# A change to a kernel

A Trainium2 kernel in raw Bass. Each change is traced through the code before it is run; then its result is given, and at the end why.

## The inputs

The reference program's inputs, by name, type and shape:

~~~text
L0_attn_x: float32 [32, 512, 256]
L0_attn_Wq: float32 [256, 256]
L0_attn_bq: float32 [256]
L0_attn_Wk: float32 [256, 256]
L0_attn_bk: float32 [256]
L0_attn_Wv: float32 [256, 256]
L0_attn_bv: float32 [256]
L0_attn_Wp: float32 [256, 256]
L0_attn_bp: float32 [256]
L0_attn_Wo: float32 [256, 256]
L0_attn_bo: float32 [256]
L0_attn_u: float32 [1, 16, 1, 16]
L0_attn_v: float32 [1, 16, 1, 16]
L0_ffn_gate_w: float32 [256, 8]
L0_ffn_w1: float32 [8, 256, 1024]
L0_ffn_w2: float32 [8, 1024, 256]
~~~

## The kernel

This version passes the check below. Parts that the changes do not touch are left out, as marked.

~~~python
from contextlib import ExitStack
import numpy as np
import concourse.bass as bass
from concourse import mybir
ALU = mybir.AluOpType
ACT = mybir.ActivationFunctionType
F32 = mybir.dt.float32
F32R = mybir.dt.float32r
BF16 = mybir.dt.bfloat16
U32 = mybir.dt.uint32
AX_X = mybir.AxisListType.X
P = 128
D = 256
DC = D // P
B = 32
S = 512
TT = S // P
H = 16
HD = D // H
NQ = 4
QH = H // NQ
GH = 2
ROWS = P // GH
COPIES = ROWS // HD
MH = P // HD
NE = 8
F = 1024
FC = F // P
CAP = 2 * S // NE
HALF = B // 2
GB = 4
# ... lines 32 to 35 left out
def wait(eng, sem, value):
    if isinstance(value, int) and value <= 0:
        return
    eng.wait_ge(sem, value)
def wait_alone(eng, sem, value):
    wait(eng, sem, value)
    if not isinstance(value, int):
        eng.nop(nofuse=True)
class Shared:
    def __init__(self, nc, ctx):
        def sb(name, words, dt=F32):
            return ctx.enter_context(nc.sbuf_tensor(name, [P, words], dt))
        self.ident = sb("ident", P)
# ... lines 49 to 59 left out
    def tokens(self):
# ... lines 61 to 76 left out
def shape_constants():
# ... lines 78 to 82 left out
    ident = np.eye(P, dtype=np.float32)
    first_row = (np.arange(2)[None, :] * HALF + np.arange(P)[:, None] // NE).astype(np.float32) * np.float32(S)
    picks_high = ((1, 1, 0, 0), (1, 0, 1, 0))
    spread = np.zeros((P, 2, 2, P), np.float32)
    for head in range(MH):
        for kind in range(2):
            for copy in range(COPIES):
                row = head % GH * ROWS + copy * HD
                spread[head * HD:(head + 1) * HD, kind, 1 - picks_high[kind][copy], row:row + HD] = np.eye(HD)
    return sinusoid, ident, first_row, spread
def attention_phase(nc, x, gate_w, w, w1, w2, consts, xn_d, xt_d, xs_d, att_d, sums_d, shared):
    sin_d, ident_d, first_row_d, spread_d = consts
    NS = 4
    PACK = P // 4
# ... lines 97 to 99 left out
    LAG = 2
    NX = 8
    NW = 4
    BH = 2 * H
    QUADS = 2 * NQ
    GROUPS = BH // GH
    NG8 = H // GH
    TILES = BH // MH
    QUERIES, KEYS = 0, 1
    ITERS = B // 2
    with ExitStack() as ctx:
        m = Memory(nc, ctx, "att")
        ident, picks, chosen = shared.ident, shared.picks, shared.chosen
        w1s, w2s = shared.weights()
        xg = shared.tokens()
        spread_at = (QH // GH * HD, QH // GH * HD + MH // GH * P + HD)
        spread_back = (QH // GH * HD, HD)
        spread = m.sb("spread", [P, spread_at[1] + MH // GH * P], F32R)
# ... lines 118 to 122 left out
        shifted = m.sb("shifted", [P, NX, TT, S])
        wst = shifted[:, 1].rearrange("p t s -> p (t s)").rearrange("p (k c n) -> p k c n", k=4, c=DC)
        sinus = shifted[:, 0].rearrange("p t s -> p (t s)")[:, 0:DC * S].rearrange("p (c s) -> p c s", c=DC)
        flat = shifted[:, :, :, :].rearrange("p k t s -> p (k t s)")
# ... lines 127 to 137 left out
        kd = m.sb("kd", [P, 2, S], F32R)
        val = m.sb("val", [P, 2, TT, H, HD + 1])
        xo = shared.ring[:, :].rearrange("p (k t c) -> p k t c", k=NW, t=TT)
        mn = m.sb("mn", [P, NX, TT])
        pt = m.sb("pt", [P, TT, S])
        osb = m.sb("osb", [P, 2, QH, P])
        rows = shared.gathered[:, DC * S:(DC + 2) * S].rearrange("p (h s) -> p h s", h=2)
        best = m.sb("best", [P, 2, CAP])
        first_row = m.sb("first_row", [P, 2])
        scores_t = pt[:, 0:2]
        probs = pt[:, 2:4].rearrange("p h (t r) -> p h t r", t=TT)
        small = osb[:, :, :, :].rearrange("p k h t -> p (k h t)")
        top, den, inv = (small[:, k * P:(k + 1) * P] for k in range(3))
        gw = small[:, 3 * P:3 * P + DC * (2 * PACK - NE)].rearrange("p (c n) -> p c n", c=DC)
        stats = small[:, 4 * P:4 * P + NS * TT * 6].rearrange("p (n t k) -> p n t k", n=NS, t=TT)
        mv = small[:, 5 * P:5 * P + NS * TT * 2].rearrange("p (n t k) -> p n t k", n=NS, t=TT)
        sd = small[:, 6 * P:6 * P + NS * TT].rearrange("p (n t) -> p n t", n=NS)
        rstd = small[:, 6 * P + NS * TT:6 * P + 2 * NS * TT].rearrange("p (n t) -> p n t", n=NS)
        eps = small[:, 7 * P:7 * P + 1]
        where = chosen[:, :].bitcast(U32).rearrange("p (h r) -> p h r", h=2)
        token = picks[:, :].bitcast(F32).rearrange("p (h r) -> p h r", h=2)
# ... lines 159 to 164 stand in the diff
        qn_k = qn[:, 1]
        op = m.ps("op", [P, S])
        mp = m.ps("mp", [P, S])
        bias_k, bias_p = vectors[:, 1], vectors[:, 2]
        gate_in = m.sem("gate_in")
        padded = m.sem("padded")
        spread_zero = m.sem("spread_zero")
        eps_set = m.sem("eps_set")
        x_in = [m.sem(f"x_in{s}") for s in range(NS)]
        stat = m.sem("stat")
        aggr = m.sem("aggr")
        root = m.sem("root")
        recip = m.sem("recip")
        normed = m.sem("normed")
        turned = m.sem("turned")
        copied = m.sem("copied")
        scored = m.sem("scored")
        kept = m.sem("kept")
        xn_stored = [m.sem(f"xn_stored{s}") for s in range(NS)]
        xt_stored = [m.sem(f"xt_stored{s}") for s in range(NS)]
        by_token = m.sem("by_token")
# ... lines 186 to 228 left out
        x_written = [m.sem(f"x_written{k}") for k in range(NX)]
        x_shifted = [m.sem(f"x_shifted{k}") for k in range(NX)]
# ... lines 231 to 233 left out
        t_full = m.sem("t_full")
        t_out_dve = m.sem("t_out_dve")
        t_out_act = m.sem("t_out_act")
# ... lines 237 to 239 left out
        def even_group(kk, last):
            g = kk // GH + 1
            return g if kk % GH == 0 and not (last and g >= GROUPS) else None
        def odd_group(kk, last):
            g = (kk + 7) // GH
            return g if kk % GH == 1 and not (last and g >= GROUPS) else None
        def query_tile(kk, last):
            t = (kk + 3) // MH + 1
            return t if kk % MH == 5 and not (last and t >= TILES) else None
        def key_tile(kk, last):
            t = (kk - 3) // MH + 1
            return t if kk % MH == 3 and not (last and t >= TILES) else None
        def values_at(kk, last):
            half = {9: 0, H - 1: 1}.get(kk % H)
            return (kk // H + 1, half) if half is not None and not (last and kk // H + 1 >= 2) else None
        def picks_at(i, kk):
            n = i * BH + kk
# ... lines 257 to 259 left out
        def of_slot(kk):
            return kk % NX, kk // NX
        def of_head(kk):
            j = kk % GH
            return slice(j * ROWS, (j + 1) * ROWS)
        with nc.Block() as block:
            @block.sync
            def _(sp):
# ... lines 268 to 279 left out
                sp.dma_start(ident[:, :], ident_d).then_inc(gate_in, 16)
# ... lines 281 to 286 left out
                for kind in range(2):
                    for k in range(MH // GH):
                        rows = slice(k * GH * HD, (k + 1) * GH * HD)
                        at = spread_at[kind] + k * P
                        sp.dma_start(spread[rows, at:at + P].bitcast(F32), spread_d[rows, kind, 0]).then_inc(const_in, 16)
# ... lines 292 to 308 left out
                def write_x(i, kk):
                    slot, turn = of_slot(kk)
                    wait_alone(sp, x_shifted[slot], (i * (BH // NX) + turn) * 16)
                    for half in range(2):
                        rows = slice(2 * half, 2 * half + 2)
                        wait_alone(sp, x_out, (i * BH + kk) * 2 + half + 1)
                        sp.dma_start(xs_d[slot].rearrange("(p t c) -> p t c", t=TT, c=S + 1)[:, rows], xo[:, kk % NW, rows]).then_inc(x_written[slot], 16)
                def store_o(i, q):
                    wait_alone(sp, o_out, i * QUADS + q + 1)
                    at = bass.ds(i * 2 + q // NQ, 1)
                    dst = att_d[at].rearrange("o (q h v) t -> (o q) v h t", q=NQ, h=QH)
                    for t in range(TT):
                        sp.dma_start(dst[q % NQ, :, :, t * P:(t + 1) * P], osb[32 * t:32 * t + HD, q % 2]).then_inc(o_stored[q % 2], 16)
                    for t in range(TT):
                        row = 32 * t + HD
                        sp.dma_start(sums_d[at].rearrange("o (q h) t -> (o q) h t", q=NQ)[q % NQ:q % NQ + 1, :, t * P:(t + 1) * P],
# ... lines 325 to 330 left out
                def body(i):
                    first = isinstance(i, int) and i == 0
                    last = isinstance(i, int) and i == ITERS - 1
                    for kk in range(BH):
                        if not (last and kk + LEAD - 1 >= BH):
# ... lines 336 to 340 left out
                        if last and kk == BH - 2:
                            for k in range(NX):
                                sp.wait_ge(x_written[k], B * H // NX * 32)
                            load_first(sp, w1, 0, w1s).then_inc(shared.w1_in, 16)
                            load_second(sp, w2, 0, w2s).then_inc(shared.w2_in, 16)
                for i in range(ITERS):
                    body(i)
                store_o(ITERS - 1, QUADS - 2)
                store_o(ITERS - 1, QUADS - 1)
# ... lines 350 to 352 left out
            def _(pool):
                pool.memset(spread[:, :].bitcast(F32), 0.0).then_inc(spread_zero, 1)
                pool.memset(val[:, :, :, :, :], 0.0).then_inc(ones_set, 1)
                wait_alone(pool, ones_set, 1)
                pool.memset(val[:, :, :, :, HD:HD + 1], 1.0).then_inc(ones_set, 1)
# ... lines 358 to 362 left out
                def split_queries(v, k, spread_full, high, low):
                    wait_alone(pool, spread_full, v * (MH // GH))
                    pool.tensor_copy(by_tile(qc[:, k, 0]), in_order(qn[:, k])).then_inc(high, 1)
                    wait_alone(pool, high, v + 1)
                    pool.tensor_tensor(by_tile(qc[:, k, 1]), in_order(qn[:, k]), by_tile(qc[:, k, 0].bitcast(F32)),
                                       ALU.subtract).then_inc(low, 1)
                def with_v(i, t):
                    v = i * TILES + t
                    wait_alone(pool, q_kept, v * 2 + 2)
                    split_queries(v, 1, qv_full, qv_high, qv_low)
                def with_u(i, t):
                    v = i * TILES + t
                    wait_alone(pool, q_kept, v * 2 + 2)
                    split_queries(v, 0, qu_full, qu_high, qu_low)
                def keys(i, t):
                    v = i * TILES + t
                    wait_alone(pool, k_kept, v + 1)
                    wait_alone(pool, kd_full, v * (MH // GH))
                    pool.tensor_copy(kc[:, 0], qn_k).then_inc(k_high, 1)
                    wait_alone(pool, k_high, v + 1)
                    pool.tensor_tensor(kc[:, 1], qn_k, kc[:, 0].bitcast(F32), ALU.subtract).then_inc(k_low, 1)
                def split_xt(b, s):
                    wait_alone(pool, xt_in, (b + 1) * 16)
                    wait_alone(pool, q_full, (b - 1) * (H // MH))
                    wait_alone(pool, k_full, (b - 1) * (H // MH))
                    wait_alone(pool, v_full, (b - 1) * 2)
                    pool.tensor_copy(xt[:, s, 0], xf[:, :, :]).then_inc(xt_high, 1)
                    wait_alone(pool, xt_high, b + 1)
                    pool.tensor_tensor(xt[:, s, 1], xf[:, :, :], xt[:, s, 0].bitcast(F32), ALU.subtract).then_inc(xt_low, 1)
# ... lines 392 to 398 stand in the diff
                pool.wait_ge(p_out_act, NG8 // 2)
                with_v(0, 0)
                keys(0, 0)
                with_u(0, 0)
                pool.wait_ge(p_low, DC)
                pool.wait_ge(w_low, 1)
                read_x(0, 0)
                for n in range(NS):
                    pool.wait_ge(xn_stored[n], 16 * (B // NS))
                    pool.wait_ge(xt_stored[n], 16 * (B // NS))
                read_x(0, 1)
                read_x(0, 2)
                with_v(0, 1)
                split_xt(1, 1)
                def body(i):
                    last = isinstance(i, int) and i == ITERS - 1
                    for kk in range(BH):
                        t = kk // MH + 1
                        if not (last and kk + LEAD - 2 >= BH):
                            read_x(i, kk + LEAD - 2)
                        if kk % MH == 4 and not (last and t >= TILES):
                            keys(i, t)
                        if kk % MH == 5 and not (last and t >= TILES):
                            with_u(i, t)
                        if kk % MH == 6 and t % 2 and not last:
                            split_xt(i * 2 + 2 + t // 2, t // 2)
                        if kk % MH == MH - 1 and not (last and t + 1 >= TILES):
                            with_v(i, t + 1)
                for i in range(ITERS):
# ... lines 428 to 437 left out
            def _(act):
# ... lines 439 to 442 left out
                def copy_turned(b):
                    act.wait_ge(turned, b + 1)
                    wait(act, xt_stored[b % NS], b // NS * 16)
                    wait(act, scored, b - NS + 1)
                    act.activation(xts[:, b % NS].rearrange("p c (q t) -> p c q t", t=TT),
                                   quad[:, b % 2].rearrange("p c (t q) -> p c q t", t=TT), ACT.Copy).then_inc(copied, 1)
# ... lines 449 to 451 left out
                def keep_queries(i, t):
                    v = i * TILES + t
                    act.wait_ge(q_full, v + 1)
                    wait(act, qu_low, v)
                    wait(act, qv_low, v)
                    wait(act, k_low, v)
# ... lines 458 to 464 left out
                for b in range(B):
# ... lines 466 to 472 left out
                    if b == 5:
                        act.activation(wqkv[:, 0], wst[:, 0:3], ACT.Copy).then_inc(w_high, 1)
                    if 6 <= b < 6 + NG8 // 2:
                        g = 2 * (b - 6) + 1
                        act.wait_ge(p_spread, g + 1)
                        act.activation(pos[:, g], op[:, :], ACT.Copy).then_inc(p_out_act, 1)
                    if b == 22:
                        act.wait_ge(biased, 2)
                        keep_queries(0, 0)
                    if b == 25:
                        keep_keys(0, 0)
                copy_turned(B - 1)
                def x_evacuate(i, kk, half):
                    if half == 0 and not (isinstance(i, int) and i * BH + kk < NW):
                        slot, turn = of_slot(kk - NW)
                        act.wait_ge(x_written[slot], (i * (BH // NX) + turn + 1) * 32)
                    act.wait_ge(x_full, (i * BH + kk) * 2 + half + 1)
                    act.activation(xo[:, kk % NW, 2 * half:2 * half + 2, 1:S + 1], xp[:, :, :], ACT.Copy).then_inc(x_out, 1)
                def exponential(i, kk, t):
                    act.wait_ge(added, (i * BH + kk) * TT + t + 1)
                    act.activation(shifted[:, kk % NX, t], shifted[:, kk % NX, t], ACT.Exp, bias=mn[:, kk % NX, t:t + 1],
# ... lines 494 to 502 stand in the diff
                    wait(act, o_stored[q % 2], (u - q % 2) * (TT * 16))
                    act.activation(osb[:, q % 2].rearrange("p h t -> p (h t)"), op[:, :], ACT.Copy).then_inc(o_out, 1)
                act.wait_ge(edge_set, 1)
                for k in range(LEAD - 1):
                    x_evacuate(0, k, 0)
                    x_evacuate(0, k, 1)
                    if k == 0:
                        act.wait_ge(scored, B)
                        act.activation(scores_t, tp[:, :, :], ACT.Copy).then_inc(kept, 1)
                act.wait_ge(step, 2)
                act.activation(p3, p3, ACT.Exp).then_inc(exped, 1)
                x_evacuate(0, LEAD - 1, 0)
                x_evacuate(0, LEAD - 1, 1)
                keep_queries(0, 1)
                exponential(0, 0, 0)
                def body(i):
                    first = isinstance(i, int) and i == 0
                    last = isinstance(i, int) and i == ITERS - 1
                    for kk in range(BH):
                        positions = not (last and kk + LEAD >= BH)
                        queries = query_tile(kk - 1, last) if kk else None
                        keys = key_tile(kk - 1, last) if kk else None
# ... lines 525 to 529 left out
                        if keys is not None:
                            keep_keys(i, keys)
# ... lines 532 to 538 left out
                        if not (first and kk < LAG):
                            t_evacuate(i, kk - LAG)
                        if kk % QH == 2 and not (first and kk < QH):
                            o_evacuate(i, kk // QH - 1)
                for i in range(ITERS):
                    body(i)
                for t in range(1, TT):
                    exponential(ITERS, -1, t)
                for k in range(LAG):
                    t_evacuate(ITERS, k - LAG)
                o_evacuate(ITERS - 1, QUADS - 1)
            @block.vector
            def _(dve):
# ... lines 552 to 560 left out
                def normalise(b):
# ... lines 562 to 565 left out
                    wait(dve, xn_stored[k], b // NS * 16)
                    wait(dve, turned, b - NS + 1)
                    for t in range(TT):
                        ins = dve.tensor_scalar(xn[:, k, t], xin[:, k, t], mv[:, k, t, 0:1], rstd[:, k, t:t + 1], ALU.subtract, ALU.mult)
                    ins.then_inc(normed, 1)
# ... lines 571 to 574 left out
                def qv_evacuate(i, g):
                    v = i * GROUPS + g
                    dve.wait_ge(qv_full, v + 1)
                    wait(dve, x_full, (v - 1) * GH * 2)
                    dve.tensor_copy(qv[:, g % 2], mp[:, :]).then_inc(qv_out, 1)
                def qu_evacuate(i, g):
                    v = i * GROUPS + g
                    dve.wait_ge(qu_full, v + 1)
                    wait(dve, s_full, (v - 1) * GH * TT)
                    dve.tensor_copy(qu[:, g % 2], mp[:, :]).then_inc(qu_out, 1)
                def kd_evacuate(i, g):
                    v = i * GROUPS + g
                    dve.wait_ge(kd_full, v + 1)
                    wait(dve, s_full, (v - 1) * GH * TT)
                    dve.tensor_copy(kd[:, g % 2], mp[:, :]).then_inc(kd_out, 1)
                def stage_v(i, bb, half):
                    b = i * 2 + bb
                    dve.wait_ge(v_full, b * 2 + half + 1)
                    wait(dve, o_full, (b - 1) * H)
                    dve.tensor_tensor(val[:, bb % 2, 2 * half:2 * half + 2, :, 0:HD],
                                      mp[:, :].rearrange("p (t h v) -> p t h v", t=2, h=H),
                                      bv[:, :].rearrange("p (h v) -> p h v", h=H).unsqueeze(1).to_broadcast([P, 2, H, HD]),
                                      ALU.add).then_inc(v_ready, 1)
                def add(i, kk, t):
                    n = i * BH + kk
                    if t == 0:
                        slot, turn = of_slot(kk)
                        wait_alone(dve, x_shifted[slot], (i * (BH // NX) + turn + 1) * 16)
                    wait_alone(dve, s_full, n * TT + t + 1)
                    dve.tensor_tensor_reduce(out=shifted[:, kk % NX, t], in0=sp_[:, t % 2], in1=shifted[:, kk % NX, t], scale=-0.25,
                                             scalar=-NEG, op0=ALU.add, op1=ALU.min,
# ... lines 606 to 615 stand in the diff
                    wait(dve, taken[h], 3 * k + j // 2)
                    if j < 2:
                        dve.max(best[:, h, eight], rows[:, h]).then_inc(taken[h], 1)
                    elif j < 4:
                        dve.max_index(where[:, h, eight], best[:, h, eight], rows[:, h]).then_inc(taken[h], 1)
                    else:
                        dve.match_replace(rows[:, h], best[:, h, eight], rows[:, h], -1.0).then_inc(taken[h], 1)
                def list_tokens():
                    for h in range(2):
                        dve.wait_ge(taken[h], 3 * (CAP // 8))
                        dve.tensor_copy(token[:, h], where[:, h]).then_inc(listed, 1)
                    for h in range(2):
                        dve.wait_ge(listed, h + 1)
                        dve.tensor_scalar(token[:, h], token[:, h], first_row[:, h:h + 1], None, ALU.add).then_inc(listed, 1)
                def keep_lists():
                    dve.wait_ge(back, 1)
                    dve.tensor_copy(picks[:, :], mp[:, 0:2 * P]).then_inc(picked, 1)
                    dve.tensor_copy(chosen[:, :], mp[:, 2 * P:4 * P]).then_inc(picked, 1)
                statistics(0)
                for b in range(B):
                    if b + 1 < B:
# ... lines 637 to 677 left out
                dve.tensor_copy(rows[:, :, :], tp[:, :, :]).then_inc(row, 1)
                dve.wait_ge(row, 1)
                def body(i):
                    first = isinstance(i, int) and i == 0
                    last = isinstance(i, int) and i == ITERS - 1
                    for kk in range(BH):
                        even, odd = even_group(kk, last), odd_group(kk, last)
                        values = values_at(kk, last)
                        turning = not (first and kk < LAG)
                        add(i, kk, 1)
                        add(i, kk, 2)
                        if turning:
                            t_evacuate(i, kk - LAG, 0)
                            t_evacuate(i, kk - LAG, 1)
# ... lines 692 to 696 left out
                        if not (last and kk == BH - 1):
                            add(i, kk + 1, 0)
                        if turning:
                            t_evacuate(i, kk - LAG, 2)
# ... lines 701 to 711 left out
                for i in range(ITERS):
                    body(i)
                for k in range(LAG):
                    for t in range(TT - 1):
                        t_evacuate(ITERS, k - LAG, t)
            @block.tensor
            def _(pe):
                def turn_batch(b):
                    pe.wait_ge(normed, b + 1)
                    wait(pe, copied, b - 1)
                    for c in range(DC):
                        for t in range(TT):
                            ins = pe.transpose(quad[:, b % 2, c, t * P:(t + 1) * P], xn[:, b % NS, t, c * P:(c + 1) * P], ident[:, :])
                    ins.then_inc(turned, 1)
                def score(b):
                    pe.wait_ge(copied, b + 1)
                    group, v = b // 4, b % 4
                    of_group = slice(group % 4 * PACK, (group % 4 + 1) * PACK)
                    for c in range(DC):
                        ins = pe.matmul(tp[of_group, group // 4, :], gw[:, c, PACK - NE - v * NE:2 * PACK - NE - v * NE],
                                        xts[:, b % NS, c, :], start=(v == 0 and c == 0), stop=(v == 3 and c == DC - 1))
                    ins.then_inc(scored, 1)
                def project_positions(c):
                    for k in range(DC):
                        ins = pe.matmul((mp, op)[c][:, :], wst[:, 3, k, c * P:(c + 1) * P], sinus[:, k, :], start=(k == 0), stop=(k == DC - 1))
# ... lines 737 to 745 stand in the diff
                    else:
                        wait(pe, p_out_dve, g // 2)
                    c = g * GH // MH
                    spread_out((mp, op)[g % 2][:, :], KEYS, g, qc[:, c, 0], qc[:, c, 1]).then_inc(p_spread, 1)
                def project(k, t, sem):
                    s = t // DC % 2
                    for n, (wi, xi) in enumerate(SPLITS):
                        for c in range(DC):
                            ins = pe.matmul(mp[:, :], wqkv[:, wi, k, c, t % DC * P:(t % DC + 1) * P], xt[:, s, xi, c, :],
                                            start=(n == 0 and c == 0), stop=(n == 2 and c == DC - 1))
                    ins.then_inc(sem, 1)
                def project_q(i, t):
                    pe.wait_ge(xt_low, i * 2 + t // DC + 1)
                    project(0, t, q_full)
                def project_k(i, t):
                    project(1, t, k_full)
                def project_v(i, bb, half):
                    s = bb % 2
                    for t in range(2):
                        tok = (2 * half + t) * P
                        for n, (wi, xi) in enumerate(SPLITS):
                            for c in range(DC):
                                ins = pe.matmul(mp[:, t * D:(t + 1) * D], xt[:, s, xi, c, tok:tok + P], wqkv[:, wi, 2, c, :],
                                                start=(n == 0 and c == 0), stop=(n == 2 and c == DC - 1))
                    ins.then_inc(v_full, 1)
                def spread_qv(i, g):
                    v = i * TILES + g // (MH // GH)
# ... lines 773 to 775 left out
                def spread_qu(i, g):
                    v = i * TILES + g // (MH // GH)
# ... lines 778 to 780 left out
                def spread_kd(i, g):
                    t = g // (MH // GH)
# ... lines 783 to 785 left out
                def odd_done(i, kk, last):
                    v_done = i * 4 + 2 + 2 * ((kk + 1) // H) + (1 if (kk + 1) % H > 9 else 0)
                    if kk % MH == 5 and query_tile(kk, last) is not None:
                        pe.wait_ge(q_kept, (i * TILES + query_tile(kk, last) + 1) * 2)
                    elif kk % MH == 3 and key_tile(kk, last) is not None:
# ... lines 791 to 797 left out
                def position(i, kk, t):
                    n = i * BH + kk
                    if t == 0:
                        pe.wait_ge(qv_out, i * GROUPS + kk // GH + 1)
                    if t % 2 == 0:
                        wait(pe, x_out, n * 2 + t // 2)
                    rows = of_head(kk)
                    ins = pe.matmul(xp[:, t % 2, :], qv[rows, kk // GH % 2, t * P:(t + 1) * P], pos[rows, kk // GH % NG8, :], start=True, stop=True)
                    if t % 2:
                        ins.then_inc(x_full, 1)
                def content(i, kk, t):
                    n = i * BH + kk
                    if t == 0:
                        pe.wait_ge(qu_out, i * GROUPS + kk // GH + 1)
                        pe.wait_ge(kd_out, i * GROUPS + kk // GH + 1)
                    wait(pe, added, n * TT + t - 1)
                    rows = of_head(kk)
                    pe.matmul(sp_[:, t % 2, :], qu[rows, kk // GH % 2, t * P:(t + 1) * P], kd[rows, kk // GH % 2, :],
                              start=True, stop=True).then_inc(s_full, 1)
                def scores(i, kk, half, last):
                    for t in (2 * half, 2 * half + 1):
                        ck, ct = (kk, t + 1) if t < TT - 1 else (kk + 1, 0)
                        if not (last and ck >= BH):
                            content(i, ck, ct)
                        if not (last and kk + LEAD >= BH):
                            position(i, kk + LEAD, t)
                def turn(i, kk, c):
                    n = i * BH + kk
                    pe.wait_ge(exp_done, (n + 1) * TT)
                    if c == 1:
                        wait(pe, t_out_act, n)
# ... lines 829 to 836 stand in the diff
                    if kk % QH == 0:
                        wait(pe, o_out, i * QUADS + kk // QH)
                    for c in range(TT):
                        if c < TT - 1:
                            pe.wait_ge(t_out_dve, n * (TT - 1) + c + 1)
                        else:
                            pe.wait_ge(t_out_act, n + 1)
                        for t in range(TT):
                            ins = pe.matmul(op[32 * t:32 * t + HD + 1, kk % QH * P:(kk % QH + 1) * P], val[:, kk // H % 2, c, kk % H, :],
                                            pt[:, c, t * P:(t + 1) * P], start=(c == 0), stop=(c == TT - 1))
                    ins.then_inc(o_full, 1)
                pe.wait_ge(gate_in, 32)
                for b in range(B):
                    turn_batch(b)
                    if b:
                        score(b - 1)
                    if b == 2:
                        pe.wait_ge(const_in, 16 * CONST_LOADS)
                    if b in (2, 3):
                        project_positions(b - 2)
                    if 6 <= b < 6 + NG8 // 2:
                        pe.wait_ge(p_low, DC)
                        spread_positions(2 * (b - 6))
                        spread_positions(2 * (b - 6) + 1)
                    if b == 14:
                        pe.wait_ge(w_low, 1)
                        pe.wait_ge(xt_low, 1)
                        pe.wait_ge(p_out_dve, NG8 // 2)
                        project_v(0, 0, 0)
                    if b == 17:
# ... lines 867 to 893 left out
                for h in range(2):
                    for t in range(TT):
                        ins = pe.transpose(gate[:, h, t], scores_t[:, h, t * P:(t + 1) * P], ident[:, :])
                ins.then_inc(by_token, 1)
# ... lines 898 to 902 left out
                spread_qu(0, 0)
                pe.wait_ge(qu_out, 1)
                project_q(0, 1)
                pe.wait_ge(step, 2)
                content(0, 0, 0)
                pe.wait_ge(step, 5)
                for h in range(2):
                    for t in range(TT):
                        ins = pe.transpose(tp[:, h, t * P:(t + 1) * P], probs[:, h, t], ident[:, :])
                ins.then_inc(by_expert, 1)
                pe.wait_ge(q_kept, 4)
                pe.wait_ge(row, 1)
                def body(i):
                    first = isinstance(i, int) and i == 0
                    last = isinstance(i, int) and i == ITERS - 1
                    for kk in range(BH):
                        even, odd = even_group(kk, last), odd_group(kk, last)
                        values = values_at(kk, last)
                        turning = not (first and kk < LAG)
                        scores(i, kk, 0, last)
                        if not (first and kk < LAG + 1):
                            times_values(i, kk - LAG - 1)
                        if turning:
                            turn(i, kk - LAG, 0)
                            turn(i, kk - LAG, 1)
                        if even is not None:
                            if not (first and kk == 0):
                                odd_done(i, kk - 1, last)
                            if kk and odd_group(kk - 1, last) is None:
                                pe.wait_ge(qu_out, i * GROUPS + even)
                            spread_kd(i, even)
                        if odd is not None:
                            pe.wait_ge(qu_out, i * GROUPS + even_group(kk - 1, last) + 1)
                            spread_qv(i, odd)
                        scores(i, kk, 1, last)
                        if turning:
                            turn(i, kk - LAG, 2)
                            turn(i, kk - LAG, 3)
                        if even is not None:
                            pe.wait_ge(kd_out, i * GROUPS + even + 1)
                            spread_qu(i, even)
                        if odd is not None:
                            pe.wait_ge(qv_out, i * GROUPS + odd + 1)
                        if query_tile(kk, last) is not None:
                            project_q(i, query_tile(kk, last))
                        if key_tile(kk, last) is not None:
                            project_k(i, key_tile(kk, last))
                        if values:
                            project_v(i, *values)
                        if lists_at(i, kk):
                            pe.wait_ge(listed, 4)
                            for h in range(2):
                                pe.transpose(mp[:, h * P:(h + 1) * P], token[:, h], ident[:, :])
                                ins = pe.transpose(mp[:, (2 + h) * P:(3 + h) * P], best[:, h], ident[:, :])
                            ins.then_inc(back, 1)
                for i in range(ITERS):
                    body(i)
                times_values(ITERS, -LAG - 1)
                for k in range(LAG):
                    for t in range(TT):
                        turn(ITERS, k - LAG, t)
                    times_values(ITERS, k - LAG)
CONST_LOADS = 2 + 2 * (P // HD // GH) + 4 + 5 + 1
def ffn_phase(nc, x, Wo, bo, w1, w2, xn_d, shared, ffn_d, att_d, sums_d, inv_d, mid_d, out):
    MIX = 1
    with ExitStack() as ctx:
        m = Memory(nc, ctx, "ffn")
        ident = shared.ident
        picks = shared.picks[:, :].rearrange("p (b e) -> p b e", e=NE)
        probs = shared.chosen[:, :].rearrange("p (b e) -> p b e", e=NE)
        w1s, w2s = shared.weights()
        rest = shared.ring[:, DC * F + FC * D:]
        ys = rest[:, 0:2 * GB * D].rearrange("p (s k d) -> p s k d", s=2, k=GB)
        zero = rest[:, 2 * GB * D:2 * GB * D + TT * D]
        hf = rest[:, 2 * GB * D + TT * D:2 * GB * D + TT * D + 2 * S].rearrange("p (k s) -> p k s", k=2)
        xg = shared.tokens()
        w1_in, w2_in, x_in = shared.w1_in, shared.w2_in, shared.x_in
        w1p = m.sb("w1p", [P, 2, DC, F], F32R)
        w2p = m.sb("w2p", [P, 2, FC, D], F32R)
        xp = m.sb("xp", [P, 2, 2, DC, GB * CAP], F32R)
        hp = m.sb("hp", [P, 2, 2, FC, S], F32R)
        sums = m.sb("sums", [P, B * H * S // P])
        wo = m.sb("wo", [P, DC, D])
        bob = m.sb("bob", [P, D])
        heads = m.sb("heads", [P, 2 * 2, DC, S])
        tokens = m.sb("tokens", [P, 2 * 2, TT, D])
        yb = m.sb("yb", [P, 2, TT, D], BF16)
        att, inv = heads[:, 0:2], heads[:, 2:4]
        xi, mid = tokens[:, 0:2], tokens[:, 2:4]
# ... lines 992 to 1027 left out
        def result(g, k):
            if g % 2 == 0:
                return tokens[:, k]
# ... lines 1031 to 1037 left out
        with nc.Block() as block:
            @block.sync
            def _(sp):
# ... lines 1041 to 1048 left out
                for g in range(NG):
                    rows = ffn_d[g * GB * S:(g + 1) * GB * S].rearrange("(p k r) d -> p k (r d)", p=P, r=TT)
                    sp.dma_start(rows, zero.unsqueeze(1).to_broadcast([P, GB * S // P // TT, TT * D])).then_inc(zeroed[g], 16)
# ... lines 1052 to 1057 left out
                def load_mid(b, s):
                    wait_alone(sp, a_full, b - 1)
                    sp.dma_start(att[:, s], att_d[bass.ds(b, 1)].rearrange("o (c p) t -> p (o c) t", p=P)).then_inc(m_in[s], 16)
                    for c in range(DC):
                        of_c = inv_d[bass.ds(b, 1), c * (H // DC):(c + 1) * (H // DC)]
                        sp.dma_start(inv[:, s, c], of_c.rearrange("o h t -> (o h) t").unsqueeze(1).to_broadcast([H // DC, HD, S])
# ... lines 1064 to 1069 left out
                def load_mids(g):
# ... lines 1071 to 1073 left out
                    wait(sp, stored[g % 2], g // 2 * GB * 16)
                    for k in range(GB):
                        sp.dma_start(result(g, k), mid_d[g * GB + k].rearrange("(p t) d -> p t d", p=P)).then_inc(t_in[g % 2], 16)
                def load_sums(g):
                    sp.wait_ge(y_stored[g % 2], ((NE - 1) * NG // 2 + g // 2 + 1) * GB * 16)
                    for k in range(GB):
                        b = g * GB + k
                        wait(sp, rounded, (g - 1) * GB + k + 1)
# ... lines 1082 to 1147 left out
            def _(act):
                def split_w1(e, f):
                    wait(act, up_full, (e * NG - 1) * FC + f + 1)
                    act.wait_ge(w1_in, (e + 1) * 16)
                    cols = slice(f * P, (f + 1) * P)
                    act.activation(w1p[:, 0, :, cols], w1s[:, :, cols], ACT.Copy).then_inc(w1_high, 1)
                def split_w2(e, half):
                    wait(act, (y_half, y_full)[half], e * NG * GB)
                    act.wait_ge(w2_in, (e + 1) * 16)
                    rows = slice(half * FC // 2, (half + 1) * FC // 2)
                    act.activation(w2p[:, 0, rows], w2s[:, rows, :], ACT.Copy).then_inc(w2_high, 1)
                def split_x(e, g):
                    t = e * NG + g
                    act.wait_ge(x_turned, t + 1)
                    wait(act, up_full, (t - 1) * FC)
                    act.activation(xp[:, g % 2, 0], tx[:, :, :], ACT.Copy).then_inc(x_high, 1)
                def round_sum(g, k):
                    b = g * GB + k
                    act.wait_ge(r_in[k], (g + 1) * 16)
                    wait(act, summed, b - 1)
                    act.activation(yb[:, k % 2], ysum[:, k], ACT.Copy).then_inc(rounded, 1)
                def body(e, mixing=False):
                    last = isinstance(e, int) and e == NE - 1
                    for g in range(NG):
                        t = e * NG + g
                        for f in range(FC):
                            act.wait_ge(up_full, t * FC + f + 1)
                            if f == 0:
                                wait(act, y_full, (t - 1) * GB)
                            act.activation(hp[:, g % 2, 0, f], up[:, f % 4], ACT.Gelu_apprx_tanh).then_inc(h_high, 1)
                            wait(act, h_low, t * FC + f - 1)
# ... lines 1179 to 1195 left out
            def _(dve):
# ... lines 1197 to 1200 left out
                def y_evacuate(e, g, k):
                    t = e * NG + g
                    dve.wait_ge(y_full, t * GB + k + 1)
                    if k == 0:
                        wait(dve, y_stored[g % 2], (e * (NG // 2) + g // 2) * (GB * 16))
                    prob = probs[:, g % NG * GB + k, bass.ds(e + g // NG, 1)]
                    dve.tensor_scalar(ys[:, g % 2, k], yp[:, k % 2, 0:D], prob, None, ALU.mult).then_inc(y_out, 1)
                def split_w1(e, f):
                    dve.wait_ge(w1_high, e * FC + f + 1)
                    cols = slice(f * P, (f + 1) * P)
                    dve.tensor_tensor(w1p[:, 1, :, cols], w1s[:, :, cols], w1p[:, 0, :, cols].bitcast(F32), ALU.subtract).then_inc(w1_low, 1)
                def split_w2(e, half):
                    dve.wait_ge(w2_high, e * 2 + half + 1)
                    rows = slice(half * FC // 2, (half + 1) * FC // 2)
                    dve.tensor_tensor(w2p[:, 1, rows], w2s[:, rows, :], w2p[:, 0, rows].bitcast(F32), ALU.subtract).then_inc(w2_low, 1)
                def mid_evacuate(b, s):
                    dve.wait_ge(biased, b + 1)
                    dve.wait_ge(a_full, b + 1)
                    wait(dve, m_stored[s], (b // 2) * 16 if isinstance(b, int) else (b - s) * 8)
# ... lines 1220 to 1259 left out
            def _(pe):
                def down(e, g, k, half):
                    t = e * NG + g
                    if half == 0:
                        if k == 0:
                            pe.wait_ge(h_low, (t + 1) * FC)
                        wait(pe, y_out, t * GB + k - 1)
                    if k == 0:
                        pe.wait_ge(w2_low, e * 2 + half + (1 if g >= 0 else -1))
                    for f in range(4 * half, 4 * half + 4):
                        for s, (hi, wi) in enumerate(SPLITS):
                            ins = pe.matmul(yp[:, k % 2, 0:D], hp[:, g % 2, hi, f, k * CAP:(k + 1) * CAP], w2p[:, wi, f, :],
                                            start=(f == 0 and s == 0), stop=(f == FC - 1 and s == 2))
                    ins.then_inc((y_half, y_full)[half], 1)
                def times_wo(e, g, b):
                    pe.wait_ge(divided, b + 1)
                    pe.wait_ge(x_low, e * NG + g + 2)
                    for t in range(TT):
                        for c in range(DC):
                            ins = pe.matmul(ap[:, t], att[:, g % 2, c, t * P:(t + 1) * P], wo[:, c], start=(c == 0), stop=(c == DC - 1))
                    ins.then_inc(a_full, 1)
                def turn(e, g, after_mix=None):
                    t = e * NG + g
                    pe.wait_ge(x_in[g % 2], (e * (NG // 2) + g // 2 + 1) * (GB * 16))
                    wait(pe, x_low, t)
                    if after_mix is not None:
                        wait(pe, m_out, after_mix + 1)
                    for c in range(DC):
                        for k in range(GB):
                            ins = pe.transpose(tx[:, c, k * CAP:(k + 1) * CAP], xg[:, g % 2, k, c * P:(c + 1) * P], ident[:, :])
                    ins.then_inc(x_turned, 1)
                def body(e, mixing=False):
# ... lines 1292 to 1295 left out
                    for g in range(NG):
                        t = e * NG + g
                        pe.wait_ge(x_low, t + 1)
                        for f in range(FC):
                            if g == 0:
                                pe.wait_ge(w1_low, e * FC + f + 1)
                            wait(pe, h_full, t * FC + f - 3)
                            for s, (wi, xi) in enumerate(SPLITS):
                                for c in range(DC):
                                    ins = pe.matmul(up[:, f % 4, :], w1p[:, wi, c, f * P:(f + 1) * P], xp[:, g % 2, xi, c, :],
                                                    start=(s == 0 and c == 0), stop=(s == 2 and c == DC - 1))
                            ins.then_inc(up_full, 1)
                            if f == 1 and not (last and g == NG - 1):
                                turn(e, g + 1, (e - MIX) * NG + g - 1 if mix_at(e, mixing) else None)
# ... lines 1310 to 1313 left out
                turn(0, 0)
# ... lines 1315 to 1318 left out
def build(nc, x, Wq, bq, Wk, bk, Wv, bv, Wp, bp, Wo, bo, u, v, gate_w, w1, w2, out):
    names = ("sinusoid", "ident", "first_row", "spread")
# ... lines 1321 to 1323 left out
    ffn_d = nc.dram_tensor("ffn_d", [B * S, D], F32).ap()
# ... lines 1325 to 1331 left out
    with ExitStack() as ctx:
        shared = Shared(nc, ctx)
        attention_phase(nc, x, gate_w, weights, w1, w2, (c["sinusoid"], c["ident"], c["first_row"], c["spread"]), xn_d, xt_d, xs_d,
# ... lines 1335 to 1357 left out
~~~

## The check

Each version is built for the chip and then run in the instruction-level simulator with its race detector on. The run must end, and the outputs must be finite and agree with the reference within bounds. A version can fail by a data race, a semaphore race, a deadlock, NaN or inf, wrong values, a read of memory that it has not written, or a refusal by the build. The simulator fills memory that was never written with NaN and refuses most reads of bytes that still belong to an earlier tile. The race detector takes semaphore waits and drains, with what follows from them, as order. Queue order serves between TensorE's matmuls and transposes, except in the row-tile case below; on another engine it does not order a compute instruction's write after an earlier compute instruction's read, whatever the distance. It also counts as data races, when nothing orders them, two engines on one PSUM bank and 32-partition quadrant, reads included; two matmuls from different row tiles of one tiling mode into one bank and quadrant; and two Pool instructions in which different Q7 cores both read or both write the same 16 partitions, the cores being counted from each operand's start partition. A wait on an engine's compute instruction covers its earlier compute instructions. Most reads of SBUF or PSUM bytes last written under another tensor's name are refused, padding included.

## Change 1, to the kernel above

~~~diff
--- before.py
+++ after.py
@@ -159,6 +159,11 @@
         quad = m.ps("quad", [P, 2, 2, S])
         xp, sp_ = quad[:, 0], quad[:, 1]
         tp = m.ps("tp", [P, 2, S])
+        halves = tp[:, :, :].rearrange("p r (c t n) -> p r c t n", c=2, t=TT)
+        def turned_half(c):
+            return halves[:, :, c].rearrange("p r t n -> p t r n")
+        def by_half(tokens):
+            return tokens.rearrange("p (t r n) -> p t r n", t=TT, r=2)
         gate = sp_.rearrange("p h (t r) -> p h t r", t=TT)
         g3 = gate.rearrange("p h t (b e) -> p (h t b) e", e=NE)
         p3 = probs.rearrange("p h t (b e) -> p (h t b) e", e=NE)
@@ -392,7 +397,7 @@
                 def read_x(i, kk):
                     slot, turn = of_slot(kk)
                     wait_alone(pool, x_written[slot], (i * (BH // NX) + turn + 1) * 32)
-                    wait_alone(pool, t_full, (i * BH + kk - NX + 1) * TT)
+                    wait_alone(pool, t_full, (i * BH + kk - NX + 1) * TT * 2)
                     pool.dma_start(shifted[:, slot], xs_d[slot][S:S + S * S].rearrange("(p t c) -> p t c", t=TT, c=S)).then_inc(x_shifted[slot], 16)
                 split_xt(0, 0)
                 pool.wait_ge(p_out_dve, NG8 // 2)
@@ -494,9 +499,9 @@
                                    scale=-1.0).then_inc(exp_done, 1)
                 def t_evacuate(i, kk):
                     n = i * BH + kk
-                    act.wait_ge(t_full, (n + 1) * TT)
+                    act.wait_ge(t_full, (n + 1) * TT * 2)
                     wait(act, o_full, n)
-                    act.activation(pt[:, TT - 1], tp[:, 1], ACT.Copy).then_inc(t_out_act, 1)
+                    act.activation(by_half(pt[:, TT - 1]), turned_half(1), ACT.Copy).then_inc(t_out_act, 1)
                 def o_evacuate(i, q):
                     u = i * QUADS + q
                     act.wait_ge(o_full, (u + 1) * QH)
@@ -606,10 +611,10 @@
                                              accum_out=mn[:, kk % NX, t:t + 1]).then_inc(added, 1)
                 def t_evacuate(i, kk, t):
                     n = i * BH + kk
-                    dve.wait_ge(t_full, n * TT + t + 1)
+                    dve.wait_ge(t_full, (n * TT + t + 1) * 2)
                     if t == 0:
                         wait(dve, o_full, n)
-                    dve.tensor_copy(pt[:, t], tp[:, t % 2]).then_inc(t_out_dve, 1)
+                    dve.tensor_copy(by_half(pt[:, t]), turned_half(t % 2)).then_inc(t_out_dve, 1)
                 def pick(n):
                     k, j = divmod(n, 6)
                     h, eight = j % 2, slice(8 * k, 8 * k + 8)
@@ -737,9 +742,11 @@
                     ins.then_inc(p_full, 1)
                 def spread_out(bank, kind, g, high, low):
                     at = spread_at[kind] + g % (MH // GH) * P
-                    pe.matmul(bank, spread[:, at:at + P], high, start=True, stop=False)
+                    half = g % (MH // GH) * GH * HD // ROWS
+                    rows = slice(half * ROWS, (half + 1) * ROWS)
+                    pe.matmul(bank, spread[rows, at:at + P], high[rows], start=True, stop=False)
                     at = at - spread_back[kind]
-                    return pe.matmul(bank, spread[:, at:at + P], low, start=False, stop=True)
+                    return pe.matmul(bank, spread[rows, at:at + P], low[rows], start=False, stop=True)
                 def spread_positions(g):
                     if g % 2:
                         wait(pe, p_out_act, g // 2)
@@ -829,8 +836,11 @@
                     else:
                         wait(pe, t_out_dve, n * (TT - 1) + max(c - 1, 0))
                     for t in range(TT):
-                        ins = pe.transpose(tp[:, c % 2, t * P:(t + 1) * P], shifted[:, kk % NX, t, c * P:(c + 1) * P], ident[:, :])
-                    ins.then_inc(t_full, 1)
+                        for r in range(2):
+                            rows = slice(r * P // 2, (r + 1) * P // 2)
+                            ins = pe.transpose(halves[:, r, c % 2, t], shifted[rows, kk % NX, t, c * P:(c + 1) * P], ident[rows, rows])
+                            if t == TT - 1:
+                                ins.then_inc(t_full, 1)
                 def times_values(i, kk):
                     n = i * BH + kk
                     pe.wait_ge(v_ready, (i * 2 + kk // H + 1) * 2)
~~~

### Trace

1. The diff, hunk by hunk.
 - Views: `halves` splits `tp` ([P, 2, S], two PSUM banks of 512 fp32) as r=2, c=2, t=4, n=64. `turned_half(c)` and `by_half` are access views over `tp` and `pt`.
 - `read_x` (Pool): threshold on `t_full` is doubled.
 - ACT `t_evacuate`: `t_full` threshold is doubled; it reads `turned_half(1)` instead of `tp[:, 1]`.
 - DVE `t_evacuate`: `t_full` threshold is doubled; it reads `turned_half(t % 2)` instead of `tp[:, t % 2]`.
 - `spread_out` (PE): contraction cut from 128 partitions to 64, into `mp` or `op`.
 - `turn` (PE): eight 64-row transposes per c instead of four of 128, with two increments of `t_full`.

2. Shapes of the new transposes. The input is `shifted[rows, kk % NX, t, c * P:(c + 1) * P]`, [64, 128]; the identity is `ident[rows, rows]`, [64, 64], on the same partitions 0-63 or 64-127; the output `halves[:, r, c % 2, t]` is [128, 64]. Since out = in.T @ identity, the shapes agree. For r=1 the diagonal block of the identity is again an identity. All is fp32. The row starts 0 and 64 are legal tile positions.

3. Index mapping. Element (r, c, t, n) lies in bank r at column c*256 + t*64 + n. Query column t*128 + r*64 + n is partition r*64+n of block t, and `by_half` places it at `pt` column t*128 + r*64 + n. The read order "p t r n" has steps 64, 512, 1 on the PSUM side and 128, 64, 1 on the SBUF side, three free dims each. Values land where `times_values` reads `pt[:, c, t * P:(t + 1) * P]`. The mapping closes.

4. Do the two row tiles collide with each other? Rows 0-63 write only bank 0 and rows 64-127 only bank 1, because the bank index is r. Two row tiles never share a bank here. That suspicion closes on `halves[:, r, c % 2, t]`.

5. Counts of `t_full`. Each turn adds 2, one at t=3 for each r, so a head adds 8. DVE for head n, t waits (4n+t+1)*2: 2, 4, 6 for head 0. ACT waits 8(n+1). `read_x` waits 8 per head for (n - NX + 1) heads. All three scale alike. Could an increment of the next turn stand in for a missing one? The Trainium skill's TensorE page says MATMULs complete in program order even when row tiles overlap, so the second increment of turn c precedes the first of turn c+1. Counts close.

6. `spread_out` values. GH*HD = 32 rows belong to each group, MH // GH = 4 groups to a tile. g%4 = 0, 1 gives half 0; g%4 = 2, 3 gives half 1 (64//64 and 96//64). The rows of the block `spread_d[rows, kind, 0]` are k*32 to k*32+31, inside that half. What does the low window, shifted back by 32 or 16 columns, pick up? The last columns of the previous group's block: for queries `(1, 1, 0, 0)` leaves columns 96-127 zero, for keys `(1, 0, 1, 0)` leaves 112-127 zero. The dropped rows therefore contributed only zeros. Values are kept, including g%4 = 2, where the previous block lies in the other half.

7. `spread_out` across row tiles. Groups 1 and 2 use rows 0-63 and 64-127 into `mp`. In the loop, `spread_kd(i, even)` is followed by `pe.wait_ge(kd_out, ...)` before `spread_qu`, and in an odd slot `spread_qv` is followed by `pe.wait_ge(qv_out, ...)`; the even slot's `qu_out` is waited for before the next spread. For positions, g=2 into `mp` waits `p_out_dve` 1, so group 0 was evacuated after its matmuls finished; g=3 in `op` likewise through `p_out_act`. The two matmuls of one call share a row tile. This closes on the printed waits; the bodies of the three spread helpers are left out.

8. Does PE still avoid the `tp` banks that an evacuation is reading? The waits in `turn` are unchanged: c=1 has `wait(pe, t_out_act, n)`; otherwise `wait(pe, t_out_dve, n * (TT - 1) + max(c - 1, 0))`. For head n the values are: c=0, DVE 3n; c=1, ACT n; c=2, DVE 3n+1; c=3, DVE 3n+2. Before the change c chose the bank: turn 1 filled bank 1 while DVE copied bank 0. Now c chooses a 256-column half, and every turn writes both banks.

9. First trip, i=0, kk=2, n=0. PE runs `turn(0, 0, 0)`, writing columns 0-255 of banks 0 and 1, and `t_full` reaches 2. PE goes straight to `turn(0, 0, 1)`: `wait(pe, t_out_act, 0)` returns at once, `exp_done` >= 4 already held, and it writes columns 256-511 of banks 0 and 1. DVE meanwhile passes `t_full` >= 2 and runs `tensor_copy(by_half(pt[:, 0]), turned_half(0))`, reading columns 0-255 of both banks over all 128 partitions.
 Is there an edge from that read to turn 1? No: `t_out_dve` is next waited for at c=2 (>= 1). Is there an edge from turn 1 to that read? No: the read waits for 2, which turn 0 alone supplies. The two touch the same bank and all four quadrants and are unordered. The bytes are disjoint, but the Trainium skill's PSUM page counts a different address in the same bank and quadrant as a collision, and the check does too.

10. Middle trip, n=9. c=0 waits `t_out_dve` >= 27, not ACT; ACT's copy of head 8, c=3 (columns 256-511 of both banks, `t_out_act` 9) may still be running while PE writes columns 0-255 of both. The ACT wait comes only at c=1. In addition c=3 waits for DVE 29, that is c=1, so DVE may be reading c=2 in both banks while PE writes c=3; and ACT's read of c=3 and DVE's read of c=2 are not ordered against each other once `t_full` is 80. These are further bank conflicts, PE against ACT and ACT against DVE.

11. Last trip, the tail after `body`: `turn(ITERS, k - LAG, t)` for t in 0..3 runs with the same waits, so the pattern repeats for n=62 and 63. `times_values` waits for all evacuations of its head, but it comes after all four turns.

12. Other hazards. Liveness: no wait was added, and every threshold is reached (PE supplies 8 per head), so no deadlock appears. Same-address overwrites: c=2 reuses half 0 after DVE's c=0 copy; c=3 reuses half 1 after c=1; c=1 of the next head waits for ACT. So the bytes are protected and values would be right; only bank sharing is not.

13. Weighing. The mapping, counts, operand shapes and the narrowed contraction all hold. The first fault met is at head 0: PE's turn 1 writes banks 0 and 1 of `tp` while DVE's copy of turn 0 reads the same banks, with no semaphore path either way. It rests wholly on printed lines and is absent of order on every schedule. The forecast is a data race of the PSUM bank kind.

Verdict before the run: it fails with a data race (chance of passing: 3 in 100).

### Result

The version failed with a data race.

~~~text
PsumBankConflict: PSUM bank conflict (core 0): DVE READ(att_tp) and the earlier PE WRITE(att_tp) both use PSUM bank 4, partitions 0-31, and nothing orders them: the earlier instruction is PE instruction #472 and engine DVE is only synchronized with PE instructions through #465.
Prior Instruction I-28292 :  PE Matmult out=[dt.float32@att_tp_set+448:[[1024, 128], [1, 64]]] in=[dt.float32@ident_set:[[128, 64], [1, 64]], dt.float32@att_shifted_set+1664:[[16384, 64], [1, 128]]] start_tensor_calc=True stop_tensor_calc=True is_transpose=True tile_size=(64, 128) tile_position=(0, 0)  update:S[att_t_full]++1
Current Instruction I-16805 : DVE TensorCopy wait:S[att_t_full]>=2 out=[dt.float32@att_pt_set:[[2048, 128], [1, 512]]] in=[dt.float32@att_tp_set:[[1024, 128], [64, 4], [512, 2], [1, 64]]]  update:S[att_t_out_dve]++1
~~~

## Trying a fix

Step 9 found this: PE #472 is the t=3, r=0 transpose of turn 1, at offset 448 in bank 4, and DVE's wait for 2 reaches only #465, the end of turn 0. Two turns must fill the banks before any copy; the copies must finish before the next pair. Step 10's DVE and ACT reads need order too.

~~~diff
--- before.py
+++ after.py
@@ -501,4 +501,5 @@
                     n = i * BH + kk
                     act.wait_ge(t_full, (n + 1) * TT * 2)
+                    act.wait_ge(t_out_dve, (n + 1) * (TT - 1))
                     wait(act, o_full, n)
                     act.activation(by_half(pt[:, TT - 1]), turned_half(1), ACT.Copy).then_inc(t_out_act, 1)
@@ -612,5 +613,5 @@
                 def t_evacuate(i, kk, t):
                     n = i * BH + kk
-                    dve.wait_ge(t_full, (n * TT + t + 1) * 2)
+                    dve.wait_ge(t_full, (n * TT + t // 2 * 2 + 2) * 2)
                     if t == 0:
                         wait(dve, o_full, n)
@@ -832,8 +833,8 @@
                     n = i * BH + kk
                     pe.wait_ge(exp_done, (n + 1) * TT)
-                    if c == 1:
+                    if c == 0:
                         wait(pe, t_out_act, n)
-                    else:
-                        wait(pe, t_out_dve, n * (TT - 1) + max(c - 1, 0))
+                    if c % 2 == 0:
+                        wait(pe, t_out_dve, n * (TT - 1) + c)
                     for t in range(TT):
                         for r in range(2):
~~~

DVE now waits for 4, 4, 8 per head, so each copy follows both turns of its pair. PE waits for 3n and 3n+2 DVE copies, and for n ACT copies, before starting a pair. ACT reads only after DVE's third copy. The new ACT wait could deadlock if a left-out DVE step needed a later ACT copy, but PE's turns and DVE's adds before it need none in the printed code. A hidden row-tile fault in the narrowed spreads remains the other risk. Chance of passing: 85 in 100.

The patched version passed the check.

The run confirms that the paired order ends and passes; it was not run on a chip. The patch cures the fault and keeps both row tiles and the narrowed `spread_out`, which no run tested alone. It gives up turning the second block of a pair while the first is copied, turning c=2 while DVE copies c=1, and ACT's copy overlapping DVE's third. With this layout none of these overlaps is allowed, since every turn and every copy touches both banks. `wait(pe, t_out_act, n)` at c=0 adds no order, since `times_values` already waited.

## Why change 1 failed

`halves[:, r, c % 2, t]` makes r choose the bank of `tp` and c only a 256-column half, while the waits in `turn` were written for c choosing the bank. That protected the passing kernel: PE filled `tp[:, 1]` while DVE read `tp[:, 0]`.

The deciding rule is the check's, and the Trainium skill's PSUM page gives it too: another address in the same bank and quadrant still collides. On a chip it raises `PSUM_COLLISION` and colliding reads mostly return wrong data.

The trace in hindsight. Step 9 decided it and names the reported pair; the message confirms it.

Step 10 is false in "The ACT wait comes only at c=1": at kk=11, `times_values(i, kk - LAG - 1)` for head 8 runs before `turn(i, kk - LAG, 0)` and waits `t_out_act` 9, so ACT's copy of head 8 is finished. Its other two conflicts stand by the code: PE's c=3 against DVE's c=2 read, and ACT's c=3 read against that DVE read; no message reported either. The patched version orders both: DVE's third copy waits until c=3 is turned, and ACT waits for that copy. The trace does not list one more conflict of this kind: c=2 waits for `t_out_dve` 3n+1 only, so PE may write both banks while DVE copies c=1. The patch raises that wait to 3n+2.

Step 11 is false in "n=62 and 63": ITERS is 16 and BH 32, so the tail heads are 510 and 511.

Step 7 rests partly on left-out helper bodies; the patched version keeps the narrowed `spread_out` and passes.

To carry over. When a change re-lays a PSUM double buffer so that the phase picks columns instead of the bank, recheck each writer's wait against every reader, and the readers against each other, by bank and quadrant, not by bytes; before claiming that a wait is missing, include waits made by calls issued earlier on the same engine.
